# A change to a kernel

A Trainium2 kernel in raw Bass. Each change is traced through the code before it is run; then its result is given, and at the end why.

## The inputs

From the reference program:

~~~python
kernel_name = 'mk_cond_seq_d1_seqx_r8_f0c980'
~~~

The reference program's inputs, by name, type and shape:

~~~text
x: float32 [128, 32, 256]
cond_2048: float32 [128, 256]
L0_cond_W_ada: float32 [512, 256]
L0_cond_b_ada: float32 [512]
L0_cond_Wq: float32 [256, 256]
L0_cond_Wkd: float32 [64, 256]
L0_cond_Wku: float32 [64, 64]
L0_cond_Wvu: float32 [64, 64]
L0_cond_Wo: float32 [256, 256]
~~~

## The kernel

This version passes the check below.

~~~python
from contextlib import ExitStack
import numpy as np
import concourse.bass as bass
from concourse import mybir
F32 = mybir.dt.float32
F32R = mybir.dt.float32r
ALU = mybir.AluOpType
ACT = mybir.ActivationFunctionType
AX = mybir.AxisListType
P = 128
B, T, D = 128, 32, 256
HQ, G, HD = 16, 4, 16
J = HQ // G
HALF = HD // 2
LATENT = 64
EPS = 1e-5
THETA = 10000.0
SCALE = float(HD) ** -0.5
BU = P // T
UNITS = B * T // P
KT = D // P
GD = G * HD
DQ = HQ * HD
LOAD_AHEAD = 8
STATS, NORM, TR, MOD, QKV, ATT, PRB, OUT = 4, 3, 3, 2, 1, 0, -1, -2
BODY = 4
FIRST_FULL = 4
LAST_FULL = UNITS - STATS
FIRST, LAST = -STATS, UNITS + 2
def rope_tables():
    freqs = (1.0 / np.float32(THETA) ** (np.arange(0, HD, 2, dtype=np.float32) / np.float32(HD))).astype(np.float32)
    emb = np.arange(T, dtype=np.float32)[:, None] * freqs[None, :]
    cos, sin = np.cos(emb).astype(np.float32), np.sin(emb).astype(np.float32)
    halves = lambda first, second: np.concatenate([first, second], 1)
    plain = np.stack([halves(cos, cos), halves(sin, sin)], 1)
    swap = np.stack([halves(-sin, sin), halves(cos, -cos)], 1)
    return np.tile(np.stack([plain, swap], 1), (BU, 1, 1, 1)).astype(np.float32)
def cond_attention_kernel(nc, x, cond_t, w_ada_t, b_ada, w_q_t, w_kd, w_kuv_t, w_o_t, tables, ident, out):
    x_units = x.rearrange("(u p) d -> u p d", p=P)
    out_units = out.rearrange("(u p) d -> u p d", p=P)
    with ExitStack() as ctx:
        def sb(name, shape, dtype=F32):
            return ctx.enter_context(nc.sbuf_tensor(name, shape, dtype))
        def bank(name):
            return ctx.enter_context(nc.psum_tensor(name, [P, 512], F32))
        def sem(name):
            return ctx.enter_context(nc.semaphore(name))
        ident_sb = sb("ident_sb", [P, P])
        tab_sb = sb("tab_sb", [P, 2, 2, HD])
        cond_sb = sb("cond_sb", [P, KT, B])
        w_ada_sb = sb("w_ada_sb", [P, KT, 2 * D])
        b_ada_sb = sb("b_ada_sb", [P, 2 * KT])
        w_kd_sb = sb("w_kd_sb", [LATENT, D])
        w_kuv_sb = sb("w_kuv_sb", [LATENT, 2 * GD])
        w_qkv_sb = sb("w_qkv_sb", [P, KT, DQ + 2 * GD])
        w_hi_sb = sb("w_hi_sb", [P, KT, DQ + 2 * GD], F32R)
        w_lo_sb = sb("w_lo_sb", [P, KT, DQ + 2 * GD], F32R)
        w_o_sb = sb("w_o_sb", [P, 2, D])
        scale1_sb = sb("scale1_sb", [P, KT, B])
        shift_sb = sb("shift_sb", [P, KT, B])
        x_sb = sb("x_sb", [P, UNITS, D])
        bn_sb = sb("bn_sb", [P, 2, 6])
        mv_sb = sb("mv_sb", [P, 2, 2])
        veps_sb = sb("veps_sb", [P, 2, 1])
        const_sb = sb("const_sb", [P, 2])
        rstd_sb = sb("rstd_sb", [P, 2, 1])
        xhat_sb = sb("xhat_sb", [P, 2, D])
        h_sb = sb("h_sb", [P, 2, KT, P])
        h_hi_sb = sb("h_hi_sb", [P, 2, KT, P], F32R)
        h_lo_sb = sb("h_lo_sb", [P, 2, KT, P], F32R)
        q_rope_sb = sb("q_rope_sb", [P, 2, J * G, 2, HD])
        k_sb = sb("k_sb", [P, 2, GD])
        k_rope_sb = sb("k_rope_sb", [P, 2, G, 2, HD])
        k_swap_sb = sb("k_swap_sb", [P, 2, G, 2, HD])
        q_t_sb = sb("q_t_sb", [P, 2, BU, J, T])
        k_bd_sb = sb("k_bd_sb", [P, 2, BU, G, T])
        v_bd_sb = sb("v_bd_sb", [P, BODY, BU, G, HD])
        prob_sb = sb("prob_sb", [P, 2, BU * G, T])
        max_sb = sb("max_sb", [P, 2, BU * G])
        sum_sb = sb("sum_sb", [P, 2, BU * G])
        inv_sb = sb("inv_sb", [P, 2, BU * G])
        prob_t_sb = sb("prob_t_sb", [P, 2, BU, P])
        y_sb = sb("y_sb", [P, 2, 2, BU, T])
        xt_ps = bank("xt_ps")
        qkv_ps = bank("qkv_ps")
        qt_ps = bank("qt_ps")
        kt_ps = bank("kt_ps")
        s_ps = bank("s_ps")
        pt_ps = bank("pt_ps")
        yt_ps = bank("yt_ps")
        o_ps = bank("o_ps")
        ident_in, ada_in, kv_in, tab_in, w_in = (sem(n) for n in ("ident_in", "ada_in", "kv_in", "tab_in", "w_in"))
        const_ready = sem("const_ready")
        zeroed = sem("zeroed")
        ada_done = sem("ada_done")
        mod_ready = sem("mod_ready")
        kv_done = sem("kv_done")
        w_ready = sem("w_ready")
        w_hi_done = sem("w_hi_done")
        w_lo_done = sem("w_lo_done")
        x_in = [sem("x_in_even"), sem("x_in_odd")]
        bn_done = sem("bn_done")
        stats_done = sem("stats_done")
        veps_done = sem("veps_done")
        rstd_done = sem("rstd_done")
        norm_done = sem("norm_done")
        xt_done = sem("xt_done")
        mod_done = sem("mod_done")
        h_done = sem("h_done")
        h_hi_done = sem("h_hi_done")
        h_lo_done = sem("h_lo_done")
        qkv_done = sem("qkv_done")
        rope_done = sem("rope_done")
        k_read = sem("k_read")
        k_parts_done = sem("k_parts_done")
        k_rope_done = sem("k_rope_done")
        qt_done = sem("qt_done")
        qt_read = sem("qt_read")
        k_bd_done = sem("k_bd_done")
        v_bd_done = sem("v_bd_done")
        s_done = sem("s_done")
        max_done = sem("max_done")
        sub_done = sem("sub_done")
        exp_done = sem("exp_done")
        sum_done = sem("sum_done")
        inv_done = sem("inv_done")
        prob_done = sem("prob_done")
        pt_done = sem("pt_done")
        pt_read = sem("pt_read")
        yt_done = sem("yt_done")
        yt_read = sem("yt_read")
        o_done = sem("o_done")
        res_done = sem("res_done")
        stored = sem("stored")
        def has(u):
            return not isinstance(u, int) or 0 <= u < UNITS
        def later(u, n):
            return not isinstance(u, int) or u >= n
        def steps(eng, step):
            for i in range(FIRST, FIRST_FULL):
                step(i, i % BODY)
            with eng.Fori(FIRST_FULL // BODY, LAST_FULL // BODY) as four:
                for s in range(BODY):
                    step(four * BODY + s, s)
            for i in range(LAST_FULL, LAST):
                step(i, i % BODY)
        block = ctx.enter_context(nc.Block())
        @block.sync
        def _(sp):
            def load(u, p):
                if later(u, 2):
                    sp.wait_ge(x_in[p], 8 * (u - p))
                sp.dma_start(x_sb[:, bass.ds(u, 1), :], x_units[bass.ds(u, 1)].rearrange("u p d -> p u d")).then_inc(x_in[p], 16)
            def store(u):
                sp.wait_ge(res_done, u + 1)
                sp.dma_start(out_units[bass.ds(u, 1)].rearrange("u p d -> p u d"), x_sb[:, bass.ds(u, 1), :]).then_inc(stored, 16)
            load(0, 0)
            sp.dma_start(w_kd_sb[:], w_kd).then_inc(kv_in, 16)
            sp.dma_start(w_kuv_sb[:], w_kuv_t).then_inc(kv_in, 16)
            sp.dma_start(ident_sb[:], ident).then_inc(ident_in, 16)
            load(1, 1)
            sp.dma_start(w_qkv_sb[:, :, 0:DQ], w_q_t).then_inc(w_in, 16)
            for u in range(2, LOAD_AHEAD):
                load(u, u % 2)
            sp.dma_start(w_o_sb[:], w_o_t).then_inc(w_in, 16)
            with sp.Fori(0, (UNITS - LOAD_AHEAD) // 2) as pair:
                for p in range(2):
                    load(pair * 2 + (LOAD_AHEAD + p), p)
                    store(pair * 2 + p)
            with sp.Fori(UNITS - LOAD_AHEAD, UNITS) as u:
                store(u)
            sp.wait_ge(stored, 16 * UNITS)
        @block.gpsimd
        def _(pool):
            pool.memset(const_sb[:, 0:1], EPS).then_inc(const_ready, 1)
            pool.memset(const_sb[:, 1:2], -0.5).then_inc(const_ready, 1)
            pool.memset(v_bd_sb[:], 0.0).then_inc(zeroed, 1)
            pool.memset(k_bd_sb[:], 0.0).then_inc(zeroed, 1)
            pool.wait_ge(const_ready, 2)
            def rstd(u, p):
                pool.wait_ge(stats_done, u + 1)
                if later(u, 2):
                    pool.wait_ge(norm_done, u - 1)
                pool.tensor_tensor(veps_sb[:, p], mv_sb[:, p, 1:2], const_sb[:, 0:1], ALU.add).then_inc(veps_done, 1)
                pool.wait_ge(veps_done, u + 1)
                pool.tensor_tensor(rstd_sb[:, p], veps_sb[:, p], const_sb[:, 1:2], ALU.pow).then_inc(rstd_done, 1)
            def shift(u, p):
                pool.wait_ge(mod_done, u + 1)
                pool.tensor_tensor(
                    h_sb[:, p].rearrange("c k (b t) -> c k b t", b=BU),
                    h_sb[:, p].rearrange("c k (b t) -> c k b t", b=BU),
                    shift_sb[:, :, bass.ds(u * BU, BU)].unsqueeze(3).broadcast_to([P, KT, BU, T]),
                    ALU.add,
                ).then_inc(h_done, 1)
            def k_rope(u, p):
                if isinstance(u, int) and u == 0:
                    pool.wait_ge(tab_in, 16)
                pool.wait_ge(k_read, u + 1)
                if later(u, 2):
                    pool.wait_ge(qt_done, u - 1)
                k = k_sb[:, p].rearrange("p (g h i) -> p g h i", g=G, h=2)
                pool.tensor_tensor(
                    k_rope_sb[:, p].rearrange("p g s c -> p s g c"),
                    k_sb[:, p].rearrange("p (g c) -> p g c", g=G).unsqueeze(1).broadcast_to([P, 2, G, HD]),
                    tab_sb[:, 0].unsqueeze(2).broadcast_to([P, 2, G, HD]), ALU.mult,
                ).then_inc(k_parts_done, 1)
                for half in range(2):
                    here = slice(half * HALF, (half + 1) * HALF)
                    pool.tensor_tensor(
                        k_swap_sb[:, p, :, :, here].rearrange("p g s i -> p s g i"),
                        k[:, :, 1 - half].unsqueeze(1).broadcast_to([P, 2, G, HALF]),
                        tab_sb[:, 1, :, here].unsqueeze(2).broadcast_to([P, 2, G, HALF]), ALU.mult,
                    ).then_inc(k_parts_done, 1)
                pool.wait_ge(k_parts_done, 3 * (u + 1))
                pool.tensor_tensor(k_rope_sb[:, p], k_rope_sb[:, p], k_swap_sb[:, p], ALU.add).then_inc(k_rope_done, 1)
            def divide(u, p):
                pool.wait_ge(inv_done, u + 1)
                pool.tensor_tensor(
                    prob_sb[:, p], prob_sb[:, p],
                    inv_sb[:, p].unsqueeze(2).broadcast_to([P, BU * G, T]), ALU.mult,
                ).then_inc(prob_done, 1)
            def step(i, s):
                p = s % 2
                if has(i + MOD):
                    shift(i + MOD, p)
                if has(i + STATS):
                    rstd(i + STATS, p)
                if has(i + QKV):
                    k_rope(i + QKV, 1 - p)
                if has(i + PRB):
                    divide(i + PRB, 1 - p)
            steps(pool, step)
        @block.vector
        def _(dve):
            def stats(u, p):
                dve.wait_ge(x_in[p], 8 * (u - p) + 16)
                dve.bn_stats(bn_sb[:, p], x_sb[:, bass.ds(u, 1), :].rearrange("p u d -> p (u d)")).then_inc(bn_done, 1)
                dve.wait_ge(bn_done, u + 1)
            def stats_sum(u, p):
                dve.bn_aggr(mv_sb[:, p], bn_sb[:, p]).then_inc(stats_done, 1)
            def norm(u, p):
                dve.wait_ge(rstd_done, u + 1)
                if later(u, 2):
                    dve.wait_ge(xt_done, u - 1)
                dve.tensor_scalar(
                    xhat_sb[:, p], x_sb[:, bass.ds(u, 1), :].rearrange("p u d -> p (u d)"),
                    mv_sb[:, p, 0:1], rstd_sb[:, p], ALU.subtract, ALU.mult,
                ).then_inc(norm_done, 1)
            def mod(u, p):
                dve.wait_ge(xt_done, u + 1)
                if later(u, 2):
                    dve.wait_ge(h_lo_done, u - 1)
                dve.tensor_tensor(
                    h_sb[:, p].rearrange("c k (b t) -> c k b t", b=BU),
                    xt_ps[:, 0:D].rearrange("c (k b t) -> c k b t", k=KT, b=BU),
                    scale1_sb[:, :, bass.ds(u * BU, BU)].unsqueeze(3).broadcast_to([P, KT, BU, T]),
                    ALU.mult,
                ).then_inc(mod_done, 1)
            def rope(u, p):
                dve.wait_ge(qkv_done, u + 1)
                if later(u, 2):
                    dve.wait_ge(qt_done, u - 1)
                dve.tensor_tensor(
                    q_rope_sb[:, p].rearrange("p r s c -> p s r c"),
                    qkv_ps[:, 0:DQ].rearrange("p (r c) -> p r c", c=HD).unsqueeze(1).broadcast_to([P, 2, J * G, HD]),
                    tab_sb[:, 0].unsqueeze(2).broadcast_to([P, 2, J * G, HD]), ALU.mult,
                ).then_inc(rope_done, 1)
            scores = s_ps[:, :].rearrange("p (r s) -> p r s", s=T)
            def row_max(u, p):
                dve.wait_ge(s_done, u + 1)
                dve.tensor_reduce(max_sb[:, p], scores, AX.X, ALU.max).then_inc(max_done, 1)
            def subtract_max(u, p):
                dve.wait_ge(max_done, u + 1)
                if later(u, 2):
                    dve.wait_ge(pt_done, u - 1)
                dve.tensor_tensor(
                    prob_sb[:, p], scores, max_sb[:, p].unsqueeze(2).broadcast_to([P, BU * G, T]), ALU.subtract,
                ).then_inc(sub_done, 1)
            def row_sum(u, p):
                dve.wait_ge(exp_done, u + 1)
                dve.tensor_reduce(sum_sb[:, p], prob_sb[:, p], AX.X, ALU.add).then_inc(sum_done, 1)
            def inverse(u, p):
                dve.wait_ge(sum_done, u + 1)
                dve.reciprocal(inv_sb[:, p], sum_sb[:, p]).then_inc(inv_done, 1)
            def h_low(u, p):
                dve.wait_ge(h_hi_done, u + 1)
                if later(u, 2):
                    dve.wait_ge(qkv_done, u - 1)
                dve.tensor_tensor(h_lo_sb[:, p], h_sb[:, p], h_hi_sb[:, p].bitcast(F32), ALU.subtract).then_inc(h_lo_done, 1)
            def residual(u):
                dve.wait_ge(o_done, u + 1)
                row = x_sb[:, bass.ds(u, 1), :].rearrange("p u d -> p (u d)")
                dve.tensor_tensor(row, o_ps[:, 0:D], row, ALU.add).then_inc(res_done, 1)
            def modulation():
                dve.wait_ge(ada_in, 48)
                dve.wait_ge(ada_done, 1)
                for k in range(KT):
                    dve.tensor_scalar(scale1_sb[:, k], s_ps[:, k * P:(k + 1) * P], b_ada_sb[:, k:k + 1], 1.0,
                                      ALU.add, ALU.add).then_inc(mod_ready, 1)
                dve.wait_ge(ada_done, 2)
                for k in range(KT):
                    dve.tensor_scalar(shift_sb[:, k], yt_ps[:, k * P:(k + 1) * P], b_ada_sb[:, KT + k:KT + k + 1], None,
                                      ALU.add).then_inc(mod_ready, 1)
                dve.wait_ge(mod_ready, 2 * KT)
                dve.wait_ge(tab_in, 16)
            def weights_low():
                dve.wait_ge(w_hi_done, 1)
                dve.tensor_tensor(w_lo_sb[:], w_qkv_sb[:], w_hi_sb[:].bitcast(F32), ALU.subtract).then_inc(w_lo_done, 1)
            def step(i, s):
                p = s % 2
                if isinstance(i, int) and i + MOD == 0:
                    weights_low()
                    modulation()
                if has(i + MOD):
                    mod(i + MOD, p)
                if has(i + STATS):
                    stats(i + STATS, p)
                if has(i + NORM):
                    norm(i + NORM, 1 - p)
                if has(i + STATS):
                    stats_sum(i + STATS, p)
                if has(i + QKV):
                    rope(i + QKV, 1 - p)
                if has(i + PRB):
                    row_sum(i + PRB, 1 - p)
                if has(i + MOD):
                    h_low(i + MOD, p)
                if has(i + PRB):
                    inverse(i + PRB, 1 - p)
                if has(i + ATT):
                    row_max(i + ATT, p)
                if has(i + ATT):
                    subtract_max(i + ATT, p)
                if has(i + OUT):
                    residual(i + OUT)
            steps(dve, step)
        @block.scalar
        def _(act):
            act.dma_start(w_ada_sb[:], w_ada_t).then_inc(ada_in, 16)
            act.dma_start(cond_sb[:], cond_t).then_inc(ada_in, 16)
            act.dma_start(b_ada_sb[:], b_ada).then_inc(ada_in, 16)
            act.dma_start(tab_sb[:], tables).then_inc(tab_in, 16)
            act.wait_ge(kv_done, 1)
            act.activation(w_qkv_sb[:, :, DQ:], pt_ps[:, 0:KT * 2 * GD].rearrange("p (k n) -> p k n", k=KT),
                           ACT.Copy).then_inc(w_ready, 1)
            act.wait_ge(w_in, 16)
            act.wait_ge(w_ready, 1)
            act.activation(w_hi_sb[:], w_qkv_sb[:], ACT.Copy).then_inc(w_hi_done, 1)
            act.wait_ge(zeroed, 2)
            def y_out(u, p):
                act.wait_ge(yt_done, u + 1)
                if later(u, 2):
                    act.wait_ge(o_done, u - 1)
                heads = yt_ps[0:GD, :].rearrange("c (b j l t) -> c j l b t", b=BU, j=2, l=2)
                for half in range(2):
                    last = act.activation(y_sb[half * GD:(half + 1) * GD, p], heads[:, half], ACT.Copy)
                last.then_inc(yt_read, 1)
            def k_raw_out(u, p):
                act.wait_ge(rope_done, u + 1)
                if later(u, 2):
                    act.wait_ge(k_rope_done, u - 1)
                act.activation(k_sb[:, p], qkv_ps[:, DQ:DQ + GD], ACT.Copy).then_inc(k_read, 1)
            def v_out(u, s):
                if later(u, BODY):
                    act.wait_ge(yt_done, u - (BODY - 1))
                for b in range(BU):
                    for g in range(G):
                        c = DQ + GD + g * HD
                        last = act.activation(v_bd_sb[g * T:(g + 1) * T, s, b, g], qkv_ps[b * T:(b + 1) * T, c:c + HD], ACT.Copy)
                last.then_inc(v_bd_done, 1)
            def h_high(u, p):
                act.wait_ge(h_done, u + 1)
                if later(u, 2):
                    act.wait_ge(qkv_done, u - 1)
                act.activation(h_hi_sb[:, p], h_sb[:, p], ACT.Copy).then_inc(h_hi_done, 1)
            def pt_out(u, p):
                act.wait_ge(pt_done, u + 1)
                if later(u, 2):
                    act.wait_ge(yt_done, u - 1)
                act.activation(prob_t_sb[:, p], pt_ps[:, :].rearrange("p (b q) -> p b q", b=BU), ACT.Copy).then_inc(pt_read, 1)
            def exps(u, p):
                act.wait_ge(sub_done, u + 1)
                act.activation(prob_sb[:, p], prob_sb[:, p], ACT.Exp, scale=SCALE).then_inc(exp_done, 1)
            def q_out(u, p):
                act.wait_ge(qt_done, u + 1)
                if later(u, 2):
                    act.wait_ge(s_done, u - 1)
                act.activation(q_t_sb[:, p].rearrange("c b j t -> c j b t"),
                               qt_ps[:, :].rearrange("c (j b t) -> c j b t", j=J, b=BU), ACT.Copy).then_inc(qt_read, 1)
            def k_out(u, p):
                act.wait_ge(qt_done, u + 1)
                if later(u, 2):
                    act.wait_ge(s_done, u - 1)
                for g in range(G):
                    rows = slice(g * P // G, (g + 1) * P // G)
                    last = act.activation(k_bd_sb[rows, p, :, g], kt_ps[rows, 0:P].rearrange("c (b t) -> c b t", b=BU), ACT.Copy)
                last.then_inc(k_bd_done, 1)
            def step(i, s):
                p = s % 2
                if has(i + MOD):
                    h_high(i + MOD, p)
                if has(i + QKV):
                    k_raw_out(i + QKV, 1 - p)
                if has(i + OUT):
                    y_out(i + OUT, p)
                if has(i + QKV):
                    v_out(i + QKV, (s + QKV) % BODY)
                if has(i + QKV):
                    q_out(i + QKV, 1 - p)
                if has(i + QKV):
                    k_out(i + QKV, 1 - p)
                if has(i + ATT):
                    exps(i + ATT, p)
                if has(i + PRB):
                    pt_out(i + PRB, 1 - p)
            steps(act, step)
        @block.tensor
        def _(pe):
            pe.wait_ge(kv_in, 32)
            for k in range(KT):
                last = pe.matmul(pt_ps[:, k * 2 * GD:(k + 1) * 2 * GD], w_kd_sb[:, k * P:(k + 1) * P], w_kuv_sb[:],
                                 start=True, stop=True)
            last.then_inc(kv_done, 1)
            pe.wait_ge(ada_in, 48)
            for part, ps in enumerate((s_ps, yt_ps)):
                for m in range(KT):
                    row = part * D + m * P
                    for k in range(KT):
                        last = pe.matmul(ps[:, m * P:(m + 1) * P], w_ada_sb[:, k, row:row + P], cond_sb[:, k],
                                         start=(k == 0), stop=(k == KT - 1))
                last.then_inc(ada_done, 1)
            pe.wait_ge(ident_in, 16)
            def qkv(u, p):
                if isinstance(u, int) and u == 0:
                    pe.wait_ge(w_lo_done, 1)
                pe.wait_ge(h_hi_done, u + 1)
                if later(u, 1):
                    pe.wait_ge(v_bd_done, u)
                for h, w in ((h_hi_sb, w_lo_sb), (h_lo_sb, w_hi_sb), (h_hi_sb, w_hi_sb)):
                    if h is h_lo_sb:
                        pe.wait_ge(h_lo_done, u + 1)
                    for k in range(KT):
                        last = pe.matmul(qkv_ps[:, 0:DQ + 2 * GD], h[:, p, k], w[:, k],
                                         start=(w is w_lo_sb and k == 0), stop=(w is w_hi_sb and h is h_hi_sb and k == KT - 1))
                last.then_inc(qkv_done, 1)
            def scores(u, p):
                pe.wait_ge(qt_read, u + 1)
                pe.wait_ge(k_bd_done, u + 1)
                if later(u, 1):
                    pe.wait_ge(sub_done, u)
                else:
                    pe.wait_ge(mod_ready, 2 * KT)
                for b in range(BU):
                    last = pe.matmul(s_ps[:, b * P:(b + 1) * P], q_t_sb[:, p, b].rearrange("c j t -> c (j t)"),
                                     k_bd_sb[:, p, b].rearrange("c g t -> c (g t)"), start=True, stop=True)
                last.then_inc(s_done, 1)
            def prob_t(u, p):
                pe.wait_ge(prob_done, u + 1)
                if later(u, 1):
                    pe.wait_ge(pt_read, u)
                else:
                    pe.wait_ge(w_ready, 1)
                for b in range(BU):
                    last = pe.transpose(pt_ps[:, b * P:(b + 1) * P],
                                        prob_sb[:, p, b * G:(b + 1) * G].rearrange("p g t -> p (g t)"), ident_sb[:])
                last.then_inc(pt_done, 1)
            def xhat_t(u, p):
                pe.wait_ge(norm_done, u + 1)
                if later(u, 1):
                    pe.wait_ge(mod_done, u)
                for k in range(KT):
                    last = pe.transpose(xt_ps[:, k * P:(k + 1) * P], xhat_sb[:, p, k * P:(k + 1) * P], ident_sb[:])
                last.then_inc(xt_done, 1)
            def project(u, p):
                pe.wait_ge(yt_read, u + 1)
                if later(u, 1):
                    pe.wait_ge(res_done, u)
                else:
                    pe.wait_ge(w_in, 32)
                for l in range(2):
                    last = pe.matmul(o_ps[:, 0:D], y_sb[:, p, l].rearrange("c b t -> c (b t)"), w_o_sb[:, l],
                                     start=(l == 0), stop=(l == 1))
                last.then_inc(o_done, 1)
            def qk_t(u, p):
                pe.wait_ge(rope_done, u + 1)
                if later(u, 1):
                    pe.wait_ge(qt_read, u)
                    pe.wait_ge(k_bd_done, u)
                for j in range(J):
                    pe.transpose(qt_ps[:, j * P:(j + 1) * P], q_rope_sb[:, p, j * G:(j + 1) * G].rearrange("p g s c -> p (g s c)"), ident_sb[:])
                pe.wait_ge(k_rope_done, u + 1)
                pe.transpose(kt_ps[:, 0:P], k_rope_sb[:, p].rearrange("p g s c -> p (g s c)"), ident_sb[:]).then_inc(qt_done, 1)
            def heads_out(u, p, s):
                pe.wait_ge(pt_read, u + 1)
                pe.wait_ge(v_bd_done, u + 1)
                if later(u, 1):
                    pe.wait_ge(yt_read, u)
                for b in range(BU):
                    last = pe.matmul(yt_ps[0:GD, b * P:(b + 1) * P], v_bd_sb[:, s, b].rearrange("c g d -> c (g d)"),
                                     prob_t_sb[:, p, b], start=True, stop=True)
                last.then_inc(yt_done, 1)
            def step(i, s):
                p = s % 2
                if has(i + QKV):
                    qkv(i + QKV, 1 - p)
                if has(i + OUT):
                    heads_out(i + OUT, p, (s + OUT) % BODY)
                if has(i + ATT):
                    scores(i + ATT, p)
                if has(i + TR):
                    xhat_t(i + TR, 1 - p)
                if has(i + QKV):
                    qk_t(i + QKV, 1 - p)
                if has(i + OUT):
                    project(i + OUT, p)
                if has(i + PRB):
                    prob_t(i + PRB, 1 - p)
            steps(pe, step)
def kernel(x, cond_2048, L0_cond_W_ada, L0_cond_b_ada, L0_cond_Wq, L0_cond_Wkd, L0_cond_Wku, L0_cond_Wvu, L0_cond_Wo):
    import concourse.bacc as bacc
    from concourse.bass_utils import run_bass_kernel_spmd
    contig = np.ascontiguousarray
    by_tile = lambda w: contig(w.reshape(KT, P, -1).transpose(1, 0, 2))
    w_q, w_ku, w_vu, w_o = (np.asarray(w) for w in (L0_cond_Wq, L0_cond_Wku, L0_cond_Wvu, L0_cond_Wo))
    w_q_t = w_q.reshape(G, J, HD, D).transpose(3, 1, 0, 2).reshape(D, DQ)
    w_o_t = w_o.reshape(D, G, 2, 2, HD).transpose(2, 1, 4, 3, 0).reshape(P, 2, D)
    arrays = {
        "x": np.asarray(x).reshape(B * T, D),
        "cond_t": by_tile(np.asarray(cond_2048).T),
        "w_ada_t": by_tile(np.asarray(L0_cond_W_ada).T),
        "b_ada": contig(np.asarray(L0_cond_b_ada).reshape(2 * KT, P).T),
        "w_q_t": by_tile(w_q_t),
        "w_kd": np.asarray(L0_cond_Wkd),
        "w_kuv_t": contig(np.concatenate([w_ku.T, w_vu.T], axis=1)),
        "w_o_t": contig(w_o_t),
        "tables": rope_tables(),
        "ident": np.eye(P, dtype=np.float32),
    }
    nc = bacc.Bacc("TRN2", target_bir_lowering=False, num_devices=1)
    args = [nc.dram_tensor(n, a.shape, F32, kind="ExternalInput").ap() for n, a in arrays.items()]
    out = nc.dram_tensor("out", (B * T, D), F32, kind="ExternalOutput").ap()
    cond_attention_kernel(nc, *args, out)
    r = run_bass_kernel_spmd(nc, [arrays], core_ids=[0])
    return r.results[0]["out"].reshape(B, T, D)
~~~

## The check

Each version is built for the chip and then run in the instruction-level simulator with its race detector on. The run must end, and the outputs must be finite and agree with the reference within bounds. A version can fail by a data race, a semaphore race, a deadlock, NaN or inf, wrong values, a read of memory that it has not written, or a refusal by the build. The simulator fills memory that was never written with NaN and refuses most reads of bytes that still belong to an earlier tile.

## Change 1, to the kernel above

~~~diff
--- before.py
+++ after.py
@@ -22,11 +22,11 @@
 GD = G * HD
 DQ = HQ * HD
 LOAD_AHEAD = 8
-STATS, NORM, TR, MOD, QKV, ATT, PRB, OUT = 4, 3, 3, 2, 1, 0, -1, -2
+STATS, TR, MOD, QKV, ATT, PRB, OUT = 3, 3, 2, 1, 0, -1, -2
 BODY = 4
 FIRST_FULL = 4
-LAST_FULL = UNITS - STATS
-FIRST, LAST = -STATS, UNITS + 2
+LAST_FULL = (UNITS - STATS) // BODY * BODY
+FIRST, LAST = -STATS, UNITS - OUT
 def rope_tables():
     freqs = (1.0 / np.float32(THETA) ** (np.arange(0, HD, 2, dtype=np.float32) / np.float32(HD))).astype(np.float32)
     emb = np.arange(T, dtype=np.float32)[:, None] * freqs[None, :]
@@ -74,12 +74,12 @@
         k_swap_sb = sb("k_swap_sb", [P, 2, G, 2, HD])
         q_t_sb = sb("q_t_sb", [P, 2, BU, J, T])
         k_bd_sb = sb("k_bd_sb", [P, 2, BU, G, T])
-        v_bd_sb = sb("v_bd_sb", [P, BODY, BU, G, HD])
+        v_bd_sb = sb("v_bd_sb", [P, BODY, BU, 2, G, HD])
         prob_sb = sb("prob_sb", [P, 2, BU * G, T])
         max_sb = sb("max_sb", [P, 2, BU * G])
-        sum_sb = sb("sum_sb", [P, 2, BU * G])
-        inv_sb = sb("inv_sb", [P, 2, BU * G])
         prob_t_sb = sb("prob_t_sb", [P, 2, BU, P])
+        y_raw_sb = sb("y_raw_sb", [P, 2, 2, BU, T])
+        inv_sb = sb("inv_sb", [P, 2, 2, BU, T])
         y_sb = sb("y_sb", [P, 2, 2, BU, T])
         xt_ps = bank("xt_ps")
         qkv_ps = bank("qkv_ps")
@@ -92,6 +92,7 @@
         ident_in, ada_in, kv_in, tab_in, w_in = (sem(n) for n in ("ident_in", "ada_in", "kv_in", "tab_in", "w_in"))
         const_ready = sem("const_ready")
         zeroed = sem("zeroed")
+        ones_set = sem("ones_set")
         ada_done = sem("ada_done")
         mod_ready = sem("mod_ready")
         kv_done = sem("kv_done")
@@ -122,13 +123,12 @@
         max_done = sem("max_done")
         sub_done = sem("sub_done")
         exp_done = sem("exp_done")
-        sum_done = sem("sum_done")
-        inv_done = sem("inv_done")
-        prob_done = sem("prob_done")
         pt_done = sem("pt_done")
         pt_read = sem("pt_read")
         yt_done = sem("yt_done")
         yt_read = sem("yt_read")
+        inv_done = sem("inv_done")
+        y_done = sem("y_done")
         o_done = sem("o_done")
         res_done = sem("res_done")
         stored = sem("stored")
@@ -176,6 +176,9 @@
             pool.memset(const_sb[:, 1:2], -0.5).then_inc(const_ready, 1)
             pool.memset(v_bd_sb[:], 0.0).then_inc(zeroed, 1)
             pool.memset(k_bd_sb[:], 0.0).then_inc(zeroed, 1)
+            pool.wait_ge(zeroed, 2)
+            for g in range(G):
+                pool.memset(v_bd_sb[g * T:(g + 1) * T, :, :, 1, g], 1.0).then_inc(ones_set, 1)
             pool.wait_ge(const_ready, 2)
             def rstd(u, p):
                 pool.wait_ge(stats_done, u + 1)
@@ -213,22 +216,22 @@
                     ).then_inc(k_parts_done, 1)
                 pool.wait_ge(k_parts_done, 3 * (u + 1))
                 pool.tensor_tensor(k_rope_sb[:, p], k_rope_sb[:, p], k_swap_sb[:, p], ALU.add).then_inc(k_rope_done, 1)
-            def divide(u, p):
+            def normalise(u, p):
+                pool.wait_ge(yt_read, u + 1)
                 pool.wait_ge(inv_done, u + 1)
-                pool.tensor_tensor(
-                    prob_sb[:, p], prob_sb[:, p],
-                    inv_sb[:, p].unsqueeze(2).broadcast_to([P, BU * G, T]), ALU.mult,
-                ).then_inc(prob_done, 1)
+                if later(u, 2):
+                    pool.wait_ge(o_done, u - 1)
+                pool.tensor_tensor(y_sb[:, p], y_raw_sb[:, p], inv_sb[:, p], ALU.mult).then_inc(y_done, 1)
             def step(i, s):
                 p = s % 2
                 if has(i + MOD):
                     shift(i + MOD, p)
                 if has(i + STATS):
-                    rstd(i + STATS, p)
+                    rstd(i + STATS, 1 - p)
                 if has(i + QKV):
                     k_rope(i + QKV, 1 - p)
                 if has(i + PRB):
-                    divide(i + PRB, 1 - p)
+                    normalise(i + PRB, 1 - p)
             steps(pool, step)
         @block.vector
         def _(dve):
@@ -276,12 +279,14 @@
                 dve.tensor_tensor(
                     prob_sb[:, p], scores, max_sb[:, p].unsqueeze(2).broadcast_to([P, BU * G, T]), ALU.subtract,
                 ).then_inc(sub_done, 1)
-            def row_sum(u, p):
-                dve.wait_ge(exp_done, u + 1)
-                dve.tensor_reduce(sum_sb[:, p], prob_sb[:, p], AX.X, ALU.add).then_inc(sum_done, 1)
             def inverse(u, p):
-                dve.wait_ge(sum_done, u + 1)
-                dve.reciprocal(inv_sb[:, p], sum_sb[:, p]).then_inc(inv_done, 1)
+                dve.wait_ge(yt_done, u + 1)
+                if later(u, 2):
+                    dve.wait_ge(y_done, u - 1)
+                sums = yt_ps[GD:P, :].rearrange("c (b j l t) -> c j l b t", b=BU, j=2, l=2)
+                for half in range(2):
+                    last = dve.reciprocal(inv_sb[half * GD:(half + 1) * GD, p], sums[:, half])
+                last.then_inc(inv_done, 1)
             def h_low(u, p):
                 dve.wait_ge(h_hi_done, u + 1)
                 if later(u, 2):
@@ -314,25 +319,23 @@
                 if has(i + MOD):
                     mod(i + MOD, p)
                 if has(i + STATS):
-                    stats(i + STATS, p)
-                if has(i + NORM):
-                    norm(i + NORM, 1 - p)
+                    stats(i + STATS, 1 - p)
+                if has(i + QKV):
+                    rope(i + QKV, 1 - p)
                 if has(i + STATS):
-                    stats_sum(i + STATS, p)
-                if has(i + QKV):
-                    rope(i + QKV, 1 - p)
-                if has(i + PRB):
-                    row_sum(i + PRB, 1 - p)
+                    stats_sum(i + STATS, 1 - p)
                 if has(i + MOD):
                     h_low(i + MOD, p)
-                if has(i + PRB):
-                    inverse(i + PRB, 1 - p)
+                if has(i + OUT):
+                    residual(i + OUT)
+                if has(i + STATS):
+                    norm(i + STATS, 1 - p)
                 if has(i + ATT):
                     row_max(i + ATT, p)
                 if has(i + ATT):
                     subtract_max(i + ATT, p)
-                if has(i + OUT):
-                    residual(i + OUT)
+                if has(i + PRB):
+                    inverse(i + PRB, 1 - p)
             steps(dve, step)
         @block.scalar
         def _(act):
@@ -350,10 +353,10 @@
             def y_out(u, p):
                 act.wait_ge(yt_done, u + 1)
                 if later(u, 2):
-                    act.wait_ge(o_done, u - 1)
+                    act.wait_ge(y_done, u - 1)
                 heads = yt_ps[0:GD, :].rearrange("c (b j l t) -> c j l b t", b=BU, j=2, l=2)
                 for half in range(2):
-                    last = act.activation(y_sb[half * GD:(half + 1) * GD, p], heads[:, half], ACT.Copy)
+                    last = act.activation(y_raw_sb[half * GD:(half + 1) * GD, p], heads[:, half], ACT.Copy)
                 last.then_inc(yt_read, 1)
             def k_raw_out(u, p):
                 act.wait_ge(rope_done, u + 1)
@@ -366,7 +369,7 @@
                 for b in range(BU):
                     for g in range(G):
                         c = DQ + GD + g * HD
-                        last = act.activation(v_bd_sb[g * T:(g + 1) * T, s, b, g], qkv_ps[b * T:(b + 1) * T, c:c + HD], ACT.Copy)
+                        last = act.activation(v_bd_sb[g * T:(g + 1) * T, s, b, 0, g], qkv_ps[b * T:(b + 1) * T, c:c + HD], ACT.Copy)
                 last.then_inc(v_bd_done, 1)
             def h_high(u, p):
                 act.wait_ge(h_done, u + 1)
@@ -399,20 +402,20 @@
                 p = s % 2
                 if has(i + MOD):
                     h_high(i + MOD, p)
+                if has(i + PRB):
+                    pt_out(i + PRB, 1 - p)
                 if has(i + QKV):
                     k_raw_out(i + QKV, 1 - p)
-                if has(i + OUT):
-                    y_out(i + OUT, p)
                 if has(i + QKV):
                     v_out(i + QKV, (s + QKV) % BODY)
-                if has(i + QKV):
-                    q_out(i + QKV, 1 - p)
-                if has(i + QKV):
-                    k_out(i + QKV, 1 - p)
+                if has(i + PRB):
+                    y_out(i + PRB, 1 - p)
                 if has(i + ATT):
                     exps(i + ATT, p)
-                if has(i + PRB):
-                    pt_out(i + PRB, 1 - p)
+                if has(i + QKV):
+                    q_out(i + QKV, 1 - p)
+                if has(i + QKV):
+                    k_out(i + QKV, 1 - p)
             steps(act, step)
         @block.tensor
         def _(pe):
@@ -455,7 +458,7 @@
                                      k_bd_sb[:, p, b].rearrange("c g t -> c (g t)"), start=True, stop=True)
                 last.then_inc(s_done, 1)
             def prob_t(u, p):
-                pe.wait_ge(prob_done, u + 1)
+                pe.wait_ge(exp_done, u + 1)
                 if later(u, 1):
                     pe.wait_ge(pt_read, u)
                 else:
@@ -472,7 +475,7 @@
                     last = pe.transpose(xt_ps[:, k * P:(k + 1) * P], xhat_sb[:, p, k * P:(k + 1) * P], ident_sb[:])
                 last.then_inc(xt_done, 1)
             def project(u, p):
-                pe.wait_ge(yt_read, u + 1)
+                pe.wait_ge(y_done, u + 1)
                 if later(u, 1):
                     pe.wait_ge(res_done, u)
                 else:
@@ -495,26 +498,29 @@
                 pe.wait_ge(v_bd_done, u + 1)
                 if later(u, 1):
                     pe.wait_ge(yt_read, u)
+                    pe.wait_ge(inv_done, u)
+                else:
+                    pe.wait_ge(ones_set, G)
                 for b in range(BU):
-                    last = pe.matmul(yt_ps[0:GD, b * P:(b + 1) * P], v_bd_sb[:, s, b].rearrange("c g d -> c (g d)"),
+                    last = pe.matmul(yt_ps[:, b * P:(b + 1) * P], v_bd_sb[:, s, b].rearrange("c n g d -> c (n g d)"),
                                      prob_t_sb[:, p, b], start=True, stop=True)
                 last.then_inc(yt_done, 1)
             def step(i, s):
                 p = s % 2
                 if has(i + QKV):
                     qkv(i + QKV, 1 - p)
+                if has(i + PRB):
+                    prob_t(i + PRB, 1 - p)
                 if has(i + OUT):
-                    heads_out(i + OUT, p, (s + OUT) % BODY)
+                    project(i + OUT, p)
                 if has(i + ATT):
                     scores(i + ATT, p)
+                if has(i + PRB):
+                    heads_out(i + PRB, 1 - p, (s + PRB) % BODY)
                 if has(i + TR):
                     xhat_t(i + TR, 1 - p)
                 if has(i + QKV):
                     qk_t(i + QKV, 1 - p)
-                if has(i + OUT):
-                    project(i + OUT, p)
-                if has(i + PRB):
-                    prob_t(i + PRB, 1 - p)
             steps(pe, step)
 def kernel(x, cond_2048, L0_cond_W_ada, L0_cond_b_ada, L0_cond_Wq, L0_cond_Wkd, L0_cond_Wku, L0_cond_Wvu, L0_cond_Wo):
     import concourse.bacc as bacc
~~~

### Trace

1. The hunks, in order.
- Constants: STATS becomes 3, NORM goes. UNITS = 32, LAST_FULL = 29 // 4 * 4 = 28, FIRST = -3, LAST = 34.
- `v_bd_sb` gains an axis of 2. `sum_sb` goes, `y_raw_sb` is new, and `inv_sb` becomes [P, 2, 2, BU, T].
- Semaphores: `ones_set` and `y_done` are new, `sum_done` and `prob_done` go.
- Pool: memsets of 1.0 into `v_bd_sb[..., 1, g]`. `normalise` replaces `divide` and writes `y_sb`. `rstd` takes parity `1 - p`.
- DVE: `row_sum` goes. `inverse` reads `yt_ps[GD:P]`. The step is reordered, with `norm` at STATS.
- ACT: `y_out` writes `y_raw_sb` and moves to PRB. `v_out` writes index 0. The step is reordered.
- PE: `prob_t` waits on `exp_done`, `project` on `y_done`. `heads_out` writes all 128 partitions of `yt_ps` and moves to PRB. The step is reordered.

2. Loop range and parity. `Fori(1, 7)` covers i = 4..27, where units run from i-2 = 2 to i+3 = 30, all valid and all past the `later` thresholds except `v_out`: u = i+1 ≥ 5 ≥ BODY, which holds. Unit i+3 has parity 1-p, which matches. At i = -3, s = 1, p = 1, unit 0 gets slot 0. The `heads_out` slot (s-1) % 4 equals u % 4, the same slot `v_out` wrote.

3. The ones block. `pool.wait_ge(zeroed, 2)` orders the 1.0 memsets after the zero memset. They start at partitions 0, 32, 64, 96. ACT writes index 0 only, which is disjoint. `pe.wait_ge(ones_set, G)` precedes the first read at u = 0. The stationary operand is [128, 2·4·16 = 128], so output rows 64 + g·16 + d hold the sum over keys of group g. Their layout matches rows 0..63, so `y_raw_sb * inv_sb` pairs correctly.

4. Can the waits cycle? Step i with u = i-1 at PRB.
- PE `qkv(i+1)` needs `h_hi_done`, `h_lo_done` and `v_bd_done` from step i-1.
- `prob_t(i-1)` needs `exps(i-1)` from ACT step i-1. ACT `pt_out(i-1)` follows `h_high(i+2)`, which needs `shift(i+2)`, which needs `mod(i+2)`, which needs `xhat_t(i+2)` from PE step i-1.
- `project(i-2)` needs `normalise(i-2)` from Pool step i-1.
- `scores(i)` needs `q_out(i)`, `k_out(i)` and `subtract_max(i-1)` from step i-1.
- `heads_out(i-1)` needs `pt_out(i-1)`, which is reachable.
- `xhat_t(i+3)` needs `norm(i+3)` in DVE step i. Ahead of it stand `rope(i+1)` (needs `qkv`, earlier on PE), `h_low(i+2)`, and `residual(i-2)` (needs `project`, earlier on PE). `norm` needs `rstd(i+3)`, which needs `stats_sum(i+3)`, earlier on DVE.
- `qk_t(i+1)` needs `k_rope(i+1)`, which needs `k_raw_out(i+1)` after `rope(i+1)`.
- ACT `exps(i)` needs `subtract_max(i)`, which needs `scores(i)`.
No cycle appears in the steady state.

5. Start and loads. At i = -2 DVE runs `weights_low` and `modulation`, then `mod(0)`, whose `xhat_t(0)` ran at PE step -3. `xhat_t(1)` waits `mod_done >= 1`, which is met there. `load(8)` precedes `store(0)` on SP, and `stats(u)` needs only load u, issued after `store(u-9)`. The sequence proceeds.

6. The modulation read of `yt_ps`. `heads_out(0)` follows `scores(0)` on PE, which waits `mod_ready >= 4`. That orders the first overwrite.

7. `mv_sb` and `bn_sb`. `stats(u)` waits `bn_done >= u+1` before `bn_aggr`. `norm(u)` reads `mv_sb` after `rstd_done >= u+1`, which Pool raises after `stats_done >= u+1`. `stats_sum(u+2)` overwrites `mv_sb[:, p]` in step i+2. That step begins with `mod(i+4)`, waiting `xt_done >= i+5`; `xhat_t(i+4)` waited `norm_done >= i+5`, which covers `norm(i+3)`. That chain closes it.

8. `prob_sb`. `subtract_max(u)` waits `pt_done >= u-1`, `exps` waits `sub_done`, and `prob_t` waits `exp_done`. With `divide` gone there are no other users. `max_sb[:, p]` is rewritten at u+2 after `s_done`, and `scores(u+2)` waited `sub_done >= u+2`.

9. `y_raw_sb`, `inv_sb`, `y_sb`. Both writers wait `y_done >= u-1`. `normalise` waits `yt_read`, `inv_done` and `o_done >= u-1`. `project` waits `y_done >= u+1`. Each handoff has its wait.

10. The bank `yt_ps` now has two readers. Are they ordered?
- ACT: `act.wait_ge(yt_done, u + 1)`, then two copies from `yt_ps[0:GD, :]`.
- DVE: `dve.wait_ge(yt_done, u + 1)`, then two reciprocals from `yt_ps[GD:P, :]`.
For u = 0 both are released by `yt_done = 1` in step 1. `inverse` does not wait on `yt_read`, and `y_out` does not wait on `inv_done`. Before `inverse(0)` DVE waits `s_done >= 2`, from `scores(1)`, which precedes `heads_out(0)`. ACT's next wait on DVE, `sub_done`, comes after `y_out`. So the two reads are unordered on every unit.
ACT touches partitions 0-63, quadrants 0 and 1. DVE touches 64-127, quadrants 2 and 3. The Trainium skill, "PSUM — Partial Sum Buffer", states that two engines collide on the same bank × quadrant, reads against reads included, while different quadrants of one bank ran clean. The quadrant sets are disjoint, so by that page no collision arises. The page also calls guarding by whole bank the simple version; which granularity the detector applies, the Trainium skill does not say.

11. PE against those readers. `heads_out(u)` writes all four quadrants after `yt_read >= u` and `inv_done >= u`. Both readers of unit u-1 are complete by then.

12. `qkv_ps` readers. `k_raw_out` waits `rope_done >= u+1`, and `v_out` follows it on ACT, so DVE's read is over. `qkv(u+1)` waits `v_bd_done >= u+1`, attached to the last ACT read. `v_out(u)` overwrites slot u % 4 after `yt_done >= u-3`, which covers `heads_out(u-4)`.

13. `pt_ps` and `prob_t_sb`. `prob_t(u)` waits `pt_read >= u`; `pt_out(u)` waits `yt_done >= u-1`. `o_ps` keeps `res_done >= u`.

14. Legality of the reciprocal. One PSUM input on partitions 64-127, fp32, output to SBUF partitions 0-63 for half 0 and 64-127 for half 1. Each side has 64 partitions, starts on a quadrant boundary, and has free shape l, b, t = 2·4·32, three dimensions. The restriction on start partitions in the Trainium skill, "VectorE: DVE Perf Modes", concerns two SBUF inputs; this instruction has one input, from PSUM. `normalise` touches SBUF only, all from partition 0, so it is legal for Pool. Each sum includes exp(0) = 1, so the reciprocal is finite.

15. Space. `v_bd_sb` grows by 4 KiB per partition; `y_raw_sb` and `inv_sb` add 2 KiB each. The growth is small.

16. Weighing. No deadlock, unwritten read or wrong pairing was found. The riskiest new access is the unordered pair of reads of `yt_ps` by ACT and DVE. It is closed by the slices `yt_ps[0:GD, :]` and `yt_ps[GD:P, :]`, which fall in disjoint quadrants. A detector working per whole bank would report B at unit 0. On the printed lines the forecast is a pass.

Verdict before the run: it passes the check (chance of passing: 62 in 100).

### Result

The version failed with a data race.

~~~text
RaceCondition: Serialization hazard (Pool instruction with Q7 core 0 writing SBUF partitions 32-47 then Pool instruction with Q7 core 2 writing SBUF partitions 32-47): the earlier instruction is Pool instruction #10 and engine Pool is only synchronized with Pool instructions through #8 when the current instruction issues; two Q7 cores both reading, or both writing, the same 16 SBUF partitions at the same time can corrupt data and hang the Pool engine (seen on trn2 hardware). Make the Pool engine wait for the earlier instruction's completion before it issues the current one.
Earlier instruction:
I-168 :  PL Memset out=[dt.float32@v_bd_sb_set+65616:[[2048, 32], [128, 16], [1, 16]]] mode=Const constant=1065353216  update:S[ones_set]++1
Current instruction:
I-173 :  PL TensorTensor wait:S[stats_done]>=1 out=[dt.float32@veps_sb_set:[[2, 128], [1, 1]]] in=[dt.float32@mv_sb_set+1:[[4, 128], [1, 1]], dt.float32@const_sb_set:[[2, 128], [1, 1]]] op=AluOpType.add  update:S[veps_done]++1
~~~

## Trying a fix

Both writes named in the message are Pool's. The earlier one, #10, is a `Memset` of 1.0 counting `ones_set`; its offset 65616 is 32 * 2048 + 64 + 16, so it is g = 1, starting at partition 32. Q7 cores are counted from that start, so core 0 writes partitions 32-47. The current one is the first `tensor_tensor` of `rstd(0)`, over 128 partitions, where core 2 owns 32-47. Pool waited on `zeroed` before the loop, but afterwards only on `const_ready` and `stats_done`, neither of which follows the ones. The loop of `pool.memset(v_bd_sb[g * T:(g + 1) * T, ...` set this off; g = 2 and 3 carry the same hazard. A repair can make Pool itself wait for all G increments, or use an explicit drain on Pool, before `rstd`; PE's `ones_set` wait cannot help. Pool's other operands start at partition 0.

~~~diff
--- before.py
+++ after.py
@@ -180,4 +180,5 @@
             for g in range(G):
                 pool.memset(v_bd_sb[g * T:(g + 1) * T, :, :, 1, g], 1.0).then_inc(ones_set, 1)
+            pool.wait_ge(ones_set, G)
             pool.wait_ge(const_ready, 2)
             def rstd(u, p):
~~~

Four memsets each add 1 to `ones_set`, so a wait for G = 4 covers every shifted core mapping before a full-height Pool instruction issues. The four ones ranges do not overlap, so no wait between them is needed. The count is reachable and depends on no other engine, so no deadlock is added. The first fault may have hidden another, chiefly the unordered ACT and DVE reads of `yt_ps`, but their quadrants are disjoint. A pass is likely. Chance of passing: 85 in 100.

The patched version passed the check.

The run confirms that `pool.wait_ge(ones_set, G)` ends the reported hazard, and that the check finds no second fault behind it; the patched version was not run on a chip. The patch cures the fault by real order. It gives up the overlap of the last ones memsets with `rstd(0)`, once at the start. The rest of the change stays, and no other printed place needs the same repair.

## Why change 1 failed

The deciding rule comes from the message: between two Pool instructions with neither a wait that covers the earlier one's completion nor an explicit drain on Pool between them, different Q7 cores must not both write, or both read, the same 16 partitions, even in different tensors. The message reports harm seen on trn2. The Trainium skill, "GPSIMD Engine Reference", warns that consecutive Pool instructions are no barrier between cores. Before the change, every Pool instruction spanned all 128 partitions, so each core kept its own 16.

The trace in hindsight. Step 3 went wrong. It noted "They start at partitions 0, 32, 64, 96" and closed on the earlier zero memset, ACT's disjoint writes and `pe.wait_ge(ones_set, G)`. It never looked at the Pool instruction after the memsets. It weighed only accesses to `v_bd_sb` itself, not Pool's later writes to the same partitions in another tensor.

Step 16 therefore ranked the wrong access as riskiest. The unordered ACT and DVE reads of `yt_ps` from step 10 stand unchanged in the patched version, so the check accepts them; that pass settles nothing about the chip. One count in step 15 is off without mattering here: `inv_sb` already took 128 bytes per partition, so it adds 1,920 bytes and not 2 KiB.

To carry over. When a change adds Pool instructions whose operands start at a partition other than 0, work out which Q7 core serves each group of 16 partitions, counted from the start partition of the operand. Where an earlier and a later Pool instruction would have different cores both write, or both read, the same 16 partitions, even in different tensors, Pool itself must wait for the earlier one's completion before it issues the later one. This holds whether the shifted instruction is the earlier or the later of the two; where the same core serves those partitions in both, this hazard does not arise. A wait by another engine supplies that order only if Pool then waits on something that engine signals after its own wait, directly or through a chain of such waits and signals on further engines.
